# A hand-synchronised kernel for a layer-normalised gated linear recurrence and a ternary feed-forward, with split-precision products and shared PSUM slots and SBUF buffers

A Trainium2 kernel in raw Bass, reviewed for correctness before it was run.

## The reference

~~~python
import numpy as np
import jax
import jax.numpy as jnp
def _softmax(x, axis=-1):
    return jax.nn.softmax(x, axis=axis)
def _gelu(x):
    return jax.nn.gelu(x, approximate=True)
def _silu(x):
    return jax.nn.silu(x)
def _sigmoid(x):
    return jax.nn.sigmoid(x)
def _layernorm(x, axis=-1, eps=1e-05):
    m = jnp.mean(x, axis=axis, keepdims=True)
    v = jnp.var(x, axis=axis, keepdims=True)
    return (x - m) / jnp.sqrt(v + eps)
def _scatter_add(tgt, idx, src, axis=0):
    return tgt.at[idx].add(src)
def _segment_sum(src, seg, n):
    return jax.ops.segment_sum(src, seg, n)
kernel_name = 'mk_prb_d1_jaxref_r8_9d3cb8'
def setup_inputs(seed: int=0):
    np.random.seed(seed)
    _w = jnp.asarray
    def _L0_attn_setup():
        import jax, jax.numpy as jnp
        import numpy as np
        B, T, D, L, K = (4, 256, 256, 256, 4)
        def _reference_tuple_inner(x, w_y, b_y, w_x, b_x, conv_w, conv_b, a_param, w_ig, b_ig, w_ag, b_ag, w_out, b_out):
            Tn = x.shape[1]
            y = jax.nn.gelu(jnp.einsum('btd,dl->btl', x, w_y) + b_y, approximate=False)
            xb = jnp.einsum('btd,dl->btl', x, w_x) + b_x
            xp = jnp.pad(xb, ((0, 0), (K - 1, 0), (0, 0)))
            conv = conv_b
            for k in range(K):
                conv = conv + conv_w[k] * xp[:, k:k + Tn]
            gate_x = jax.nn.sigmoid(jnp.einsum('btl,lm->btm', conv, w_ig) + b_ig)
            gate_a = jax.nn.sigmoid(jnp.einsum('btl,lm->btm', conv, w_ag) + b_ag)
            log_a = -8.0 * gate_a * jax.nn.softplus(a_param)
            a = jnp.exp(log_a)
            mult = jnp.sqrt(1.0 - jnp.exp(2.0 * log_a))
            reset = (jnp.arange(Tn) == 0)[None, :, None]
            a = jnp.where(reset, 0.0, a)
            mult = jnp.where(reset, 1.0, mult)
            nx = gate_x * conv * mult
            def step(h, inp):
                a_t, x_t = inp
                h = a_t * h + x_t
                return (h, h)
            h0 = jnp.zeros((x.shape[0], a.shape[-1]), x.dtype)
            hn, hs = jax.lax.scan(step, h0, (a.transpose(1, 0, 2), nx.transpose(1, 0, 2)))
            h_seq = hs.transpose(1, 0, 2)
            out = jnp.einsum('btl,ld->btd', h_seq * y, w_out) + b_out
            return (out, hn)
        key = jax.random.key(seed)
        ks = jax.random.split(key, 12)
        s = 0.02
        f32 = jnp.float32
        return {'x': jax.random.normal(ks[0], (B, T, D), f32), 'w_y': jax.random.normal(ks[1], (D, L), f32) * s, 'b_y': jnp.zeros((L,), f32), 'w_x': jax.random.normal(ks[2], (D, L), f32) * s, 'b_x': jnp.zeros((L,), f32), 'conv_w': jax.random.normal(ks[3], (K, L), f32) * s, 'conv_b': jnp.zeros((L,), f32), 'a_param': jax.random.uniform(ks[4], (L,), f32, 0.5, 4.0), 'w_ig': jax.random.normal(ks[5], (L, L), f32) * s, 'b_ig': jnp.zeros((L,), f32), 'w_ag': jax.random.normal(ks[6], (L, L), f32) * s, 'b_ag': jnp.zeros((L,), f32), 'w_out': jax.random.normal(ks[7], (L, D), f32) * s, 'b_out': jnp.zeros((D,), f32)}
    _L0_attn_in = _L0_attn_setup()
    def _L0_ffn_setup():
        import jax, jax.numpy as jnp
        import numpy as np
        D_MODEL = 256
        HIDDEN = int(2 * D_MODEL * 4 / 3)
        def ternary_quant(w):
            s = jnp.mean(jnp.abs(w))
            q = jnp.clip(jnp.round(w / s), -1.0, 1.0) * s
            return w + jax.lax.stop_gradient(q - w)
        key = jax.random.key(seed)
        k0, k1, k2, k3 = jax.random.split(key, 4)
        x = jax.random.normal(k0, (4, 512, D_MODEL), dtype=jnp.float32)
        std_in = 1.0 / np.sqrt(D_MODEL)
        std_h = 1.0 / np.sqrt(HIDDEN)
        w1 = jax.random.uniform(k1, (HIDDEN, D_MODEL), jnp.float32, -std_in, std_in)
        w3 = jax.random.uniform(k2, (HIDDEN, D_MODEL), jnp.float32, -std_in, std_in)
        w2 = jax.random.uniform(k3, (D_MODEL, HIDDEN), jnp.float32, -std_h, std_h)
        return {'x': x, 'w1': w1, 'w3': w3, 'w2': w2}
    _L0_ffn_in = _L0_ffn_setup()
    _d = {'L0_attn_x': _L0_attn_in['x'], 'L0_attn_w_y': _L0_attn_in['w_y'], 'L0_attn_b_y': _L0_attn_in['b_y'], 'L0_attn_w_x': _L0_attn_in['w_x'], 'L0_attn_b_x': _L0_attn_in['b_x'], 'L0_attn_conv_w': _L0_attn_in['conv_w'], 'L0_attn_conv_b': _L0_attn_in['conv_b'], 'L0_attn_a_param': _L0_attn_in['a_param'], 'L0_attn_w_ig': _L0_attn_in['w_ig'], 'L0_attn_b_ig': _L0_attn_in['b_ig'], 'L0_attn_w_ag': _L0_attn_in['w_ag'], 'L0_attn_b_ag': _L0_attn_in['b_ag'], 'L0_attn_w_out': _L0_attn_in['w_out'], 'L0_attn_b_out': _L0_attn_in['b_out'], 'L0_ffn_w1': _L0_ffn_in['w1'], 'L0_ffn_w3': _L0_ffn_in['w3'], 'L0_ffn_w2': _L0_ffn_in['w2']}
    _x0 = _d['L0_attn_x']
    _d['L0_attn_x'] = jax.random.normal(jax.random.fold_in(jax.random.key(seed), 1), (2, 512, 256), dtype=_x0.dtype)
    del _x0
    return _d
def reference(L0_attn_x, L0_attn_w_y, L0_attn_b_y, L0_attn_w_x, L0_attn_b_x, L0_attn_conv_w, L0_attn_conv_b, L0_attn_a_param, L0_attn_w_ig, L0_attn_b_ig, L0_attn_w_ag, L0_attn_b_ag, L0_attn_w_out, L0_attn_b_out, L0_ffn_w1, L0_ffn_w3, L0_ffn_w2):
    def _L0_attn_ref(x, w_y, b_y, w_x, b_x, conv_w, conv_b, a_param, w_ig, b_ig, w_ag, b_ag, w_out, b_out):
        import jax, jax.numpy as jnp
        import numpy as np
        B, T, D, L, K = (4, 256, 256, 256, 4)
        def _reference_tuple_inner(x, w_y, b_y, w_x, b_x, conv_w, conv_b, a_param, w_ig, b_ig, w_ag, b_ag, w_out, b_out):
            Tn = x.shape[1]
            y = jax.nn.gelu(jnp.einsum('btd,dl->btl', x, w_y) + b_y, approximate=False)
            xb = jnp.einsum('btd,dl->btl', x, w_x) + b_x
            xp = jnp.pad(xb, ((0, 0), (K - 1, 0), (0, 0)))
            conv = conv_b
            for k in range(K):
                conv = conv + conv_w[k] * xp[:, k:k + Tn]
            gate_x = jax.nn.sigmoid(jnp.einsum('btl,lm->btm', conv, w_ig) + b_ig)
            gate_a = jax.nn.sigmoid(jnp.einsum('btl,lm->btm', conv, w_ag) + b_ag)
            log_a = -8.0 * gate_a * jax.nn.softplus(a_param)
            a = jnp.exp(log_a)
            mult = jnp.sqrt(1.0 - jnp.exp(2.0 * log_a))
            reset = (jnp.arange(Tn) == 0)[None, :, None]
            a = jnp.where(reset, 0.0, a)
            mult = jnp.where(reset, 1.0, mult)
            nx = gate_x * conv * mult
            def step(h, inp):
                a_t, x_t = inp
                h = a_t * h + x_t
                return (h, h)
            h0 = jnp.zeros((x.shape[0], a.shape[-1]), x.dtype)
            hn, hs = jax.lax.scan(step, h0, (a.transpose(1, 0, 2), nx.transpose(1, 0, 2)))
            h_seq = hs.transpose(1, 0, 2)
            out = jnp.einsum('btl,ld->btd', h_seq * y, w_out) + b_out
            return (out, hn)
        return _reference_tuple_inner(x, w_y, b_y, w_x, b_x, conv_w, conv_b, a_param, w_ig, b_ig, w_ag, b_ag, w_out, b_out)[0]
    def _L0_ffn_ref(x, w1, w3, w2):
        import jax, jax.numpy as jnp
        import numpy as np
        D_MODEL = 256
        HIDDEN = int(2 * D_MODEL * 4 / 3)
        def ternary_quant(w):
            s = jnp.mean(jnp.abs(w))
            q = jnp.clip(jnp.round(w / s), -1.0, 1.0) * s
            return w + jax.lax.stop_gradient(q - w)
        w1q = ternary_quant(w1)
        w3q = ternary_quant(w3)
        w2q = ternary_quant(w2)
        h1 = jnp.einsum('bsd,hd->bsh', x, w1q)
        h3 = jnp.einsum('bsd,hd->bsh', x, w3q)
        g = jax.nn.silu(h1) * h3
        return jnp.einsum('bsh,dh->bsd', g, w2q)
    x = L0_attn_x
    xn = _layernorm(x, axis=-1)
    x = x + _L0_attn_ref(xn, L0_attn_w_y, L0_attn_b_y, L0_attn_w_x, L0_attn_b_x, L0_attn_conv_w, L0_attn_conv_b, L0_attn_a_param, L0_attn_w_ig, L0_attn_b_ig, L0_attn_w_ag, L0_attn_b_ag, L0_attn_w_out, L0_attn_b_out) + _L0_ffn_ref(xn, L0_ffn_w1, L0_ffn_w3, L0_ffn_w2)
    return x
_drawn_inputs = setup_inputs
def setup_inputs(seed=0):
    import zlib
    import numpy as np
    out = dict(_drawn_inputs(seed))
    spreads = {'L0_attn_b_y': (0.0, 0.8),
     'L0_attn_b_x': (0.0, 0.8),
     'L0_attn_conv_b': (0.0, 0.8),
     'L0_attn_b_ig': (0.0, 0.8),
     'L0_attn_b_ag': (0.0, 0.8),
     'L0_attn_b_out': (0.0, 0.299)}
    factors = {'L0_attn_w_y': 8.0,
     'L0_attn_w_x': 8.0,
     'L0_attn_conv_w': 8.0,
     'L0_attn_a_param': 8.0,
     'L0_attn_w_ig': 8.0,
     'L0_attn_w_ag': 8.0,
     'L0_attn_w_out': 8.0,
     'L0_ffn_w1': 4.091,
     'L0_ffn_w3': 3.604,
     'L0_ffn_w2': 3.605}
    for name, (base, spread) in spreads.items():
        noise = np.random.default_rng([zlib.crc32(name.encode()), seed]).standard_normal(out[name].shape)
        drawn = base * np.exp(spread * noise) if base else spread * noise
        out[name] = jnp.asarray(drawn.astype(out[name].dtype))
    for name, factor in factors.items():
        out[name] = (out[name] * factor).astype(out[name].dtype)
    return out
~~~

## The kernel

A first version; none has passed the check yet.

The kernel normalises two sequences of 512 tokens, then runs the recurrent branch (GELU gate, causal convolution, two gates, scan, output projection) and the ternary-quantised SwiGLU branch on one core. Each dense product is split into a rounded high part and a residual low part, so that float32r matmuls keep near-fp32 accuracy. Both branches and all hidden chunks accumulate in one PSUM output tile per sequence. Four two-bank PSUM slots and several SBUF buffers are shared over time, and every reuse is ordered by explicit semaphores so that five engines overlap.

~~~python
from contextlib import ExitStack
import concourse.bass as bass
from concourse import mybir
P = 128
SEQS, SEQ = 2, 512
TOKENS = SEQS * SEQ
D = 256
HIDDEN = 682
TAPS = 4
KC = D // P
TILES = SEQ // P
FULL = HIDDEN // P
TAIL = HIDDEN - FULL * P
HALF = 64
W3_AT = FULL * P + HALF
W13 = W3_AT + HIDDEN
EPS = 1e-5
WEIGHTS = D * HIDDEN
MAGIC = 1.5 * 2.0 ** 23
B_Y, B_X, CONV_B, A_PARAM, B_IG, B_AG, CONV_W = (KC * i for i in range(7))
PARAMS = CONV_W + KC * TAPS
WX, WY, WIG, WAG, WOUT = range(5)
def build(nc: bass.Bass, x, dense, w13t, w2t, params, b_out, out):
    f32, f32r, bf16 = mybir.dt.float32, mybir.dt.float32r, mybir.dt.bfloat16
    ALU, ACT = mybir.AluOpType, mybir.ActivationFunctionType
    x_dram = x.rearrange("(s t p) d -> s p t d", s=SEQS, p=P)
    out_dram = out.rearrange("(s t p) d -> s p t d", s=SEQS, p=P)
    ctx = ExitStack()
    with ctx:
        def sb(name, shape, dt=f32):
            return ctx.enter_context(nc.sbuf_tensor(name, shape, dt))
        def sem(name):
            return ctx.enter_context(nc.semaphore(name))
        x_sb = sb("x_sb", [P, SEQS, TILES, D])
        xn_y = sb("xn_y", [P, SEQS * TILES * D])
        xn = xn_y[:, :].rearrange("p (s t d) -> p s t d", s=SEQS, t=TILES)
        y = xn_y[:, :].rearrange("p (s c n) -> p s c n", s=SEQS, c=KC)
        xt_hi = sb("xt_hi", [P, SEQS, KC, SEQ], f32r)
        xt_lo = sb("xt_lo", [P, SEQS, KC, SEQ], f32r)
        w_raw = sb("w_raw", [P, 5, KC, D])
        w_hi = sb("w_hi", [P, 5, KC, D], f32r)
        w_lo = sb("w_lo", [P, 5, KC, D], f32r)
        w13_raw = sb("w13_raw", [P, KC, W13])
        w13_q = sb("w13_q", [P, KC, W13], f32r)
        below = sb("below", [P, KC, W13], bf16)
        w2_raw = sb("w2_raw", [P, FULL + 1, D])
        w2_q = sb("w2_q", [P, FULL + 1, D], f32r)
        xb = sb("xb", [P, SEQS, KC, TAPS - 1 + SEQ])
        conv = sb("conv", [P, SEQS, KC, SEQ])
        conv_hi = sb("conv_hi", [P, SEQS, KC, SEQ], f32r)
        conv_lo = sb("conv_lo", [P, SEQS, KC, SEQ], f32r)
        tx = sb("tx", [P, SEQS, KC, SEQ])
        ta = sb("ta", [P, SEQS, KC, SEQ])
        g_hi = sb("g_hi", [P, FULL, SEQS, SEQ], f32r)
        g_lo = sb("g_lo", [P, FULL, SEQS, SEQ], f32r)
        gt = sb("gt", [P, SEQS, SEQ], f32r)
        gt_hi = sb("gt_hi", [P, SEQS, SEQ], f32r)
        RING = 3
        par = sb("par", [P, PARAMS])
        half_b = sb("half_b", [P, 2 * KC])
        a_rate = sb("a_rate", [P, KC])
        sp_e = sb("sp_e", [P, 3, KC])
        b_out_bc = sb("b_out_bc", [P, D])
        ident = sb("ident", [P, P])
        ones = sb("ones", [P, P])
        stats = sb("stats", [P, SEQS, TILES, 6])
        mv = sb("mv", [P, SEQS, TILES, 2])
        ln = sb("ln", [P, 8, SEQS, TILES])
        V, LOG, R0, SQ, VSQ, RSTD, SHIFT = range(7)
        abs_sum = sb("abs_sum", [P, 4])
        thr = sb("thr", [P, 2, 2])
        scale = sb("scale", [P, 3])
        inv_s2 = sb("inv_s2", [P, 1])
        quarter = sb("quarter", [P, 1])
        s32 = sb("s32", [P, 1])
        w_flat = w_raw[:, :, :, :].rearrange("p m c n -> p (m c n)")
        silu = w_flat[:, 0:RING * SEQ].rearrange("p (r n) -> p r n", r=RING)
        silu_t = w_flat[:, RING * SEQ:RING * SEQ + TOKENS]
        w13_flat = w13_raw[:, :, :].rearrange("p c n -> p (c n)")
        g = w13_flat[:, 0:RING * SEQ].rearrange("p (r n) -> p r n", r=RING)
        g_t = w13_flat[:, RING * SEQ:RING * SEQ + TOKENS]
        slot = [ctx.enter_context(nc.psum_tensor(f"slot{i}", [P, 2, SEQ], f32)) for i in range(4)]
        T_SLOT, X_SLOT, Y_SLOT = (0, 1), (2, 3), (0, 1)
        SUM_SLOT = 2
        H_SLOT = ((2, 3, 0, 3, 0), (1, 2, 3, 1, 2))
        TAIL_SLOT = 1
        GX_SLOT, GA_SLOT = (1, 2), (2, 3)
        O_SLOT = (0, 3)
        sums = slot[SUM_SLOT][:, 0, 0:3]
        x_loaded = [sem(f"x_loaded{s}") for s in range(SEQS)]
        w_loaded = [sem(f"w_loaded{m}") for m in range(5)]
        w1_loaded, w3_loaded = sem("w1_loaded"), sem("w3_loaded")
        w2_loaded = sem("w2_loaded")
        par_loaded, b_out_loaded = sem("par_loaded"), sem("b_out_loaded")
        out_stored = sem("out_stored")
        consts_set, ident_set, pads_set = sem("consts_set"), sem("ident_set"), sem("pads_set")
        quarter_set = sem("quarter_set")
        gaps_set = sem("gaps_set")
        stats_set, mv_set, v_set = sem("stats_set"), sem("mv_set"), sem("v_set")
        log_set, r0_set, rstd_step, norm_set = sem("log_set"), sem("r0_set"), sem("rstd_step"), sem("norm_set")
        xn_set, xt_psum, xt_hi_set, xt_lo_set = sem("xn_set"), sem("xt_psum"), sem("xt_hi_set"), sem("xt_lo_set")
        w_hi_set = sem("w_hi_set")
        w_lo_set = sem("w_lo_set")
        sp_abs, sp_exp, sp_log, sp_relu, rate_set, half_b_set = (
            sem("sp_abs"), sem("sp_exp"), sem("sp_log"), sem("sp_relu"), sem("rate_set"), sem("half_b_set"))
        abs13_set, abs2_set, sum13_psum, sum2_psum = (
            sem("abs13_set"), sem("abs2_set"), sem("sum13_psum"), sem("sum2_psum"))
        thr_set, scale2_set, s2_ready = sem("thr_set"), sem("scale2_set"), sem("s2_ready")
        below_set, w13_q_set, w2_round, w2_q_set = sem("below_set"), sem("w13_q_set"), sem("w2_round"), sem("w2_q_set")
        xb_psum, xb_set = sem("xb_psum"), sem("xb_set")
        tap_set, tap_step, conv_set = sem("tap_set"), sem("tap_step"), sem("conv_set")
        conv_hi_set, conv_lo_set = sem("conv_hi_set"), sem("conv_lo_set")
        y_psum, y_set = sem("y_psum"), sem("y_set")
        gx_psum, ga_psum, tx_set, ta_set = sem("gx_psum"), sem("ga_psum"), sem("tx_set"), sem("ta_set")
        a_set, a2_set, mult_set, mult0_set = sem("a_set"), sem("a2_set"), sem("mult_set"), sem("mult0_set")
        nx_step, nx_set, h_set, hy_set = sem("nx_step"), sem("nx_set"), sem("h_set"), sem("hy_set")
        hy_hi_set, hy_lo_set = sem("hy_hi_set"), sem("hy_lo_set")
        h_psum, silu_set, g_set, g_hi_set, g_lo_set = (
            sem("h_psum"), sem("silu_set"), sem("g_set"), sem("g_hi_set"), sem("g_lo_set"))
        t_psum, silu_t_set, g_t_set, gt_hi_set, gt_lo_set = (
            sem("t_psum"), sem("silu_t_set"), sem("g_t_set"), sem("gt_hi_set"), sem("gt_lo_set"))
        x_res_set, o_psum, o_set = sem("x_res_set"), sem("o_psum"), sem("o_set")
        HJ = [(s, j) for s in range(SEQS) for j in range(FULL)]
        block = ctx.enter_context(nc.Block())
        @block.sync
        def _(sp):
            def square(m):
                sp.dma_start(w_raw[:, m], dense[m].rearrange("(c p) n -> p c n", p=P)).then_inc(w_loaded[m], 16)
            sp.dma_start(x_sb[:, 0], x_dram[0]).then_inc(x_loaded[0], 16)
            square(WX)
            sp.dma_start(x_sb[:, 1], x_dram[1]).then_inc(x_loaded[1], 16)
            w13_dram = w13t.rearrange("(c p) n -> p c n", p=P)
            sp.dma_start(w13_raw[:, :, 0:HIDDEN], w13_dram[:, :, 0:HIDDEN]).then_inc(w1_loaded, 16)
            sp.dma_start(w13_raw[:, :, W3_AT:W13], w13_dram[:, :, HIDDEN:2 * HIDDEN]).then_inc(w3_loaded, 16)
            square(WY)
            sp.dma_start(w2_raw[:, 0:FULL], w2t[0:FULL * P].rearrange("(j p) n -> p j n", p=P)).then_inc(w2_loaded, 16)
            sp.wait_ge(gaps_set, 2)
            sp.dma_start(w2_raw[0:TAIL, FULL], w2t[FULL * P:HIDDEN]).then_inc(w2_loaded, 16)
            sp.dma_start(w2_raw[HALF:HALF + TAIL, FULL], w2t[FULL * P:HIDDEN]).then_inc(w2_loaded, 16)
            square(WIG)
            square(WAG)
            square(WOUT)
            for s in range(SEQS):
                for i in range(2):
                    sp.wait_ge(o_set, 2 * s + i + 1)
                    t = slice(i * TILES // 2, (i + 1) * TILES // 2)
                    sp.dma_start(out_dram[s][:, t], x_sb[:, s, t]).then_inc(out_stored, 16)
            sp.wait_ge(out_stored, 16 * 2 * SEQS)
        @block.gpsimd
        def _(pool):
            nc.gpsimd.memset(ident[:, :], 0.0).then_inc(consts_set, 1)
            nc.gpsimd.memset(w13_raw[:, :, HIDDEN:W3_AT], 0.0).then_inc(gaps_set, 1)
            nc.gpsimd.memset(w2_raw[:, FULL, :], 0.0).then_inc(gaps_set, 1)
            pool.wait_ge(consts_set, 1)
            nc.gpsimd.affine_select(out=ident[:, :], in_=ident[:, :], compare_op=ALU.not_equal, fill=1.0, base=0,
                                    pattern=[[-1, P]], channel_multiplier=1).then_inc(ident_set, 1)
            nc.gpsimd.memset(ones[:, :], 1.0).then_inc(consts_set, 1)
            nc.gpsimd.memset(abs_sum[:, 3:4], 0.0).then_inc(consts_set, 1)
            nc.gpsimd.memset(xb[:, :, :, 0:TAPS - 1], 0.0).then_inc(pads_set, 1)
            nc.gpsimd.memset(gt[:, :, :].bitcast(f32), 0.0).then_inc(pads_set, 1)
            def square_lo(m):
                pool.wait_ge(w_hi_set, m + 1)
                nc.gpsimd.tensor_tensor(w_lo[:, m], w_raw[:, m], w_hi[:, m].bitcast(f32), ALU.subtract).then_inc(w_lo_set, 1)
            def newest_tap(s):
                for c in range(KC):
                    pool.wait_ge(xb_set, KC * s + c + 1)
                    k = TAPS - 1
                    nc.gpsimd.tensor_scalar(conv[:, s, c], xb[:, s, c, k:k + SEQ],
                                            par[:, CONV_W + KC * k + c:CONV_W + KC * k + c + 1],
                                            par[:, CONV_B + c:CONV_B + c + 1], ALU.mult, ALU.add).then_inc(tap_set, 1)
            def residual(s):
                pool.wait_ge(xn_set, TILES * (s + 1))
                pool.wait_ge(b_out_loaded, 16)
                for t in range(TILES):
                    nc.gpsimd.tensor_tensor(x_sb[:, s, t], x_sb[:, s, t], b_out_bc[:, :], ALU.add).then_inc(x_res_set, 1)
            def lo_of_conv(s):
                pool.wait_ge(conv_hi_set, s + 1)
                nc.gpsimd.tensor_tensor(conv_lo[:, s], conv[:, s], conv_hi[:, s].bitcast(f32), ALU.subtract).then_inc(conv_lo_set, 1)
            def lo_of_g(n):
                s, j = HJ[n]
                pool.wait_ge(g_hi_set, n + 1)
                nc.gpsimd.tensor_tensor(g_lo[:, j, s], g[:, n % RING], g_hi[:, j, s].bitcast(f32), ALU.subtract).then_inc(g_lo_set, 1)
            square_lo(WX)
            square_lo(WY)
            pool.wait_ge(par_loaded, 16)
            newest_tap(0)
            newest_tap(1)
            square_lo(WIG)
            square_lo(WAG)
            square_lo(WOUT)
            pool.wait_ge(scale2_set, 2)
            nc.gpsimd.tensor_scalar(w2_raw[:, :, :], w2_raw[:, :, :], inv_s2[:, 0:1], MAGIC, ALU.mult, ALU.add).then_inc(w2_round, 1)
            pool.wait_ge(w2_round, 1)
            nc.gpsimd.tensor_scalar(w2_raw[:, :, :], w2_raw[:, :, :], MAGIC + 1.0, MAGIC - 1.0, ALU.min, ALU.max).then_inc(w2_round, 1)
            pool.wait_ge(w2_round, 2)
            nc.gpsimd.tensor_scalar(w2_q[:, :, :], w2_raw[:, :, :], 1.0, -MAGIC, ALU.mult, ALU.add).then_inc(w2_q_set, 1)
            lo_of_conv(0)
            lo_of_g(0)
            lo_of_g(1)
            lo_of_g(2)
            lo_of_conv(1)
            lo_of_g(3)
            lo_of_g(4)
            residual(0)
            residual(1)
            for n in range(FULL, 2 * FULL):
                lo_of_g(n)
        @block.scalar
        def _(act):
            act.dma_start(par[:, :], params).then_inc(par_loaded, 16)
            act.dma_start(b_out_bc[:, :], b_out.partition_broadcast(P)).then_inc(b_out_loaded, 16)
            def square_hi(m):
                act.wait_ge(w_loaded[m], 16)
                nc.scalar.activation(w_hi[:, m], w_raw[:, m], ACT.Copy).then_inc(w_hi_set, 1)
            act.wait_ge(par_loaded, 16)
            a_par = par[:, A_PARAM:A_PARAM + KC]
            nc.scalar.activation(sp_e[:, 0], a_par, ACT.Abs).then_inc(sp_abs, 1)
            act.wait_ge(sp_abs, 1)
            nc.scalar.activation(sp_e[:, 1], sp_e[:, 0], ACT.Exp, scale=-1.0).then_inc(sp_exp, 1)
            act.wait_ge(sp_exp, 1)
            nc.scalar.activation(sp_e[:, 2], sp_e[:, 1], ACT.Ln, bias=1.0).then_inc(sp_log, 1)
            for s in range(SEQS):
                act.wait_ge(v_set, s + 1)
                nc.scalar.activation(ln[:, LOG, s], ln[:, V, s], ACT.Ln).then_inc(log_set, 1)
                act.wait_ge(log_set, s + 1)
                nc.scalar.activation(ln[:, R0, s], ln[:, LOG, s], ACT.Exp, scale=-0.5).then_inc(r0_set, 1)
            square_hi(WX)
            def xt_hi_of(s):
                act.wait_ge(xt_psum, s + 1)
                nc.scalar.activation(xt_hi[:, s], slot[T_SLOT[s]][:, :, :], ACT.Copy).then_inc(xt_hi_set, 1)
            junk_a = tx[:, :, :, :].rearrange("p s c n -> p (s c n)")
            junk_b = ta[:, :, :, :].rearrange("p s c n -> p (s c n)")
            junk_c = g_hi[:, :, :, :].rearrange("p j s n -> p (j s n)")
            def abs_sum_of(src, chunks, junk, col, done):
                parts, n = src.shape[0], src.shape[-1]
                out = junk[0:parts, 0:chunks * n]
                if chunks > 1:
                    out = out.rearrange("p (c n) -> p c n", c=chunks)
                nc.scalar.activation(out, src, ACT.Abs, accum_out=abs_sum[0:parts, col:col + 1]).then_inc(done, 1)
            xt_hi_of(0)
            xt_hi_of(1)
            act.wait_ge(w1_loaded, 16)
            abs_sum_of(w13_raw[:, :, 0:HIDDEN], KC, junk_a, 0, abs13_set)
            act.wait_ge(w3_loaded, 16)
            abs_sum_of(w13_raw[:, :, W3_AT:W13], KC, junk_b, 1, abs13_set)
            square_hi(WY)
            def xb_of(s):
                act.wait_ge(pads_set, 1)
                act.wait_ge(xb_psum, s + 1)
                for c in range(KC):
                    nc.scalar.activation(xb[:, s, c, TAPS - 1:], slot[X_SLOT[s]][:, c], ACT.Identity,
                                         bias=par[:, B_X + c:B_X + c + 1]).then_inc(xb_set, 1)
            xb_of(0)
            act.wait_ge(w2_loaded, 48)
            act.wait_ge(consts_set, 3)
            abs_sum_of(w2_raw[:, 0:FULL, :], FULL, junk_c, 2, abs2_set)
            abs_sum_of(w2_raw[0:TAIL, FULL, :], 1, junk_c[:, FULL * D:], 3, abs2_set)
            xb_of(1)
            square_hi(WIG)
            square_hi(WAG)
            square_hi(WOUT)
            for s in range(SEQS):
                act.wait_ge(y_psum, s + 1)
                for c in range(KC):
                    nc.scalar.activation(y[:, s, c], slot[Y_SLOT[s]][:, c], ACT.Gelu,
                                         bias=par[:, B_Y + c:B_Y + c + 1]).then_inc(y_set, 1)
            def silu_of(n):
                s, j = HJ[n]
                act.wait_ge(h_psum, n + 1)
                if n >= RING:
                    act.wait_ge(g_set, n - RING + 1)
                nc.scalar.activation(silu[:, n % RING], slot[H_SLOT[s][j]][:, 0], ACT.Silu,
                                     scale=scale[:, 0:1]).then_inc(silu_set, 1)
            def g_hi_of(n):
                s, j = HJ[n]
                act.wait_ge(g_set, n + 1)
                nc.scalar.activation(g_hi[:, j, s], g[:, n % RING], ACT.Copy).then_inc(g_hi_set, 1)
            def conv_hi_of(s):
                act.wait_ge(conv_set, KC * (s + 1))
                nc.scalar.activation(conv_hi[:, s], conv[:, s], ACT.Copy).then_inc(conv_hi_set, 1)
            def gates(s):
                act.wait_ge(half_b_set, 1)
                act.wait_ge(gx_psum, s + 1)
                for c in range(KC):
                    nc.scalar.activation(tx[:, s, c], slot[GX_SLOT[s]][:, c], ACT.Tanh,
                                         scale=0.5, bias=half_b[:, c:c + 1]).then_inc(tx_set, 1)
                act.wait_ge(ga_psum, s + 1)
                for c in range(KC):
                    nc.scalar.activation(ta[:, s, c], slot[GA_SLOT[s]][:, c], ACT.Tanh,
                                         scale=0.5, bias=half_b[:, KC + c:KC + c + 1]).then_inc(ta_set, 1)
            act.wait_ge(w_lo_set, WIG + 1)
            silu_of(0)
            silu_of(1)
            g_hi_of(0)
            silu_of(2)
            conv_hi_of(0)
            g_hi_of(1)
            g_hi_of(2)
            conv_hi_of(1)
            gates(0)
            silu_of(3)
            silu_of(4)
            g_hi_of(3)
            g_hi_of(4)
            act.wait_ge(t_psum, 1)
            act.wait_ge(w_lo_set, WOUT + 1)
            nc.scalar.activation(silu_t[HALF:HALF + TAIL], slot[TAIL_SLOT][0:TAIL].rearrange("p s n -> p (s n)"), ACT.Silu,
                                 scale=scale[0:TAIL, 0:1]).then_inc(silu_t_set, 1)
            gates(1)
            act.wait_ge(g_t_set, 1)
            act.wait_ge(pads_set, 2)
            nc.scalar.activation(gt[0:TAIL].rearrange("p s n -> p (s n)"), g_t[HALF:HALF + TAIL], ACT.Copy).then_inc(gt_hi_set, 1)
            nc.scalar.activation(gt_hi[HALF:HALF + TAIL].rearrange("p s n -> p (s n)"), g_t[HALF:HALF + TAIL], ACT.Copy).then_inc(gt_hi_set, 1)
            act.wait_ge(rate_set, 2)
            for s in range(SEQS):
                for c in range(KC):
                    act.wait_ge(ta_set, KC * s + c + 1)
                    nc.scalar.activation(ta[:, s, c], ta[:, s, c], ACT.Exp, scale=a_rate[:, c:c + 1],
                                         bias=a_rate[:, c:c + 1]).then_inc(a_set, 1)
            for s in range(SEQS):
                act.wait_ge(a_set, KC * (s + 1))
                act.wait_ge(mult0_set, s + 1)
                nc.scalar.activation(xb[:, s, :, TAPS:], ta[:, s, :, 1:], ACT.Square).then_inc(a2_set, 1)
            act.wait_ge(quarter_set, 1)
            for s in range(SEQS):
                act.wait_ge(a2_set, s + 1)
                nc.scalar.activation(xb[:, s, :, TAPS:], xb[:, s, :, TAPS:], ACT.Sqrt, scale=-0.25, bias=quarter[:, 0:1]).then_inc(mult_set, 1)
            for n in range(FULL, 2 * FULL):
                silu_of(n)
                if n > FULL:
                    g_hi_of(n - 1)
                if n == FULL + 2:
                    act.wait_ge(hy_set, 1)
                    nc.scalar.activation(conv_hi[:, 0], tx[:, 0], ACT.Copy).then_inc(hy_hi_set, 1)
            g_hi_of(2 * FULL - 1)
            act.wait_ge(hy_set, 2)
            nc.scalar.activation(conv_hi[:, 1], tx[:, 1], ACT.Copy).then_inc(hy_hi_set, 1)
        @block.vector
        def _(dve):
            nc.vector.memset(quarter[:, :], 0.25).then_inc(quarter_set, 1)
            def statistics(s):
                dve.wait_ge(x_loaded[s], 16)
                for t in range(TILES):
                    nc.vector.bn_stats(stats[:, s, t], x_sb[:, s, t]).then_inc(stats_set, 1)
                for t in range(TILES):
                    dve.wait_ge(stats_set, TILES * s + t + 1)
                    nc.vector.bn_aggr(mv[:, s, t], stats[:, s, t]).then_inc(mv_set, 1)
                dve.wait_ge(mv_set, TILES * (s + 1))
                nc.vector.tensor_scalar(ln[:, V, s], mv[:, s, :, 1], EPS, None, ALU.add).then_inc(v_set, 1)
            def normalise(s):
                dve.wait_ge(r0_set, s + 1)
                k = 3 * s
                nc.vector.tensor_tensor(ln[:, SQ, s], ln[:, R0, s], ln[:, R0, s], ALU.mult).then_inc(rstd_step, 1)
                dve.wait_ge(rstd_step, k + 1)
                nc.vector.scalar_tensor_tensor(out=ln[:, VSQ, s], in0=ln[:, SQ, s], scalar=-0.5, in1=ln[:, V, s],
                                               op0=ALU.mult, op1=ALU.mult).then_inc(rstd_step, 1)
                dve.wait_ge(rstd_step, k + 2)
                nc.vector.scalar_tensor_tensor(out=ln[:, RSTD, s], in0=ln[:, VSQ, s], scalar=1.5, in1=ln[:, R0, s],
                                               op0=ALU.add, op1=ALU.mult).then_inc(rstd_step, 1)
                dve.wait_ge(rstd_step, k + 3)
                for t in range(TILES):
                    nc.vector.tensor_scalar(xn[:, s, t], x_sb[:, s, t], mv[:, s, t, 0:1], ln[:, RSTD, s, t:t + 1],
                                            ALU.subtract, ALU.mult).then_inc(xn_set, 1)
            def xt_lo_of(s):
                dve.wait_ge(xt_hi_set, s + 1)
                nc.vector.tensor_tensor(xt_lo[:, s], slot[T_SLOT[s]][:, :, :], xt_hi[:, s].bitcast(f32), ALU.subtract).then_inc(xt_lo_set, 1)
            statistics(0)
            normalise(0)
            statistics(1)
            normalise(1)
            dve.wait_ge(sp_log, 1)
            nc.vector.scalar_tensor_tensor(out=a_rate[:, :], in0=par[:, A_PARAM:A_PARAM + KC], scalar=0.0, in1=sp_e[:, 2],
                                           op0=ALU.max, op1=ALU.add).then_inc(rate_set, 1)
            nc.vector.tensor_scalar(half_b[:, :], par[:, B_IG:B_IG + 2 * KC], 0.5, None, ALU.mult).then_inc(half_b_set, 1)
            dve.wait_ge(rate_set, 1)
            nc.vector.tensor_scalar(a_rate[:, :], a_rate[:, :], -4.0, None, ALU.mult).then_inc(rate_set, 1)
            xt_lo_of(0)
            xt_lo_of(1)
            dve.wait_ge(sum13_psum, 1)
            nc.vector.tensor_scalar(thr[:, 0], sums[:, 0:2], 0.5 / WEIGHTS, None, ALU.mult).then_inc(thr_set, 1)
            nc.vector.tensor_scalar(thr[:, 1], sums[:, 0:2], -0.5 / WEIGHTS, None, ALU.mult).then_inc(thr_set, 1)
            nc.vector.tensor_scalar(scale[:, 0:2], sums[:, 0:2], 1.0 / WEIGHTS, None, ALU.mult).then_inc(thr_set, 1)
            dve.wait_ge(thr_set, 2)
            dve.wait_ge(gaps_set, 1)
            parts = (slice(0, W3_AT), slice(W3_AT, W13))
            for i, cols in enumerate(parts):
                nc.vector.tensor_scalar(below[:, :, cols], w13_raw[:, :, cols], thr[:, 1, i:i + 1], None, ALU.is_lt).then_inc(below_set, 1)
            for i, cols in enumerate(parts):
                dve.wait_ge(below_set, i + 1)
                nc.vector.scalar_tensor_tensor(out=w13_q[:, :, cols], in0=w13_raw[:, :, cols], scalar=thr[:, 0, i:i + 1],
                                               in1=below[:, :, cols], op0=ALU.is_gt, op1=ALU.subtract).then_inc(w13_q_set, 1)
            dve.wait_ge(sum2_psum, 1)
            nc.vector.tensor_scalar(scale[:, 2:3], sums[:, 2:3], 1.0 / WEIGHTS, None, ALU.mult).then_inc(s2_ready, 1)
            dve.wait_ge(s2_ready, 1)
            dve.wait_ge(thr_set, 3)
            nc.vector.reciprocal(inv_s2[:, :], scale[:, 2:3]).then_inc(scale2_set, 1)
            nc.vector.tensor_tensor(s32[:, :], scale[:, 1:2], scale[:, 2:3], ALU.mult).then_inc(scale2_set, 1)
            def convolve(s):
                for i in range(1, TAPS):
                    k = TAPS - 1 - i
                    for c in range(KC):
                        if i == 1:
                            dve.wait_ge(tap_set, KC * s + c + 1)
                        else:
                            dve.wait_ge(tap_step, KC * (TAPS - 2) * s + KC * (i - 2) + c + 1)
                        nc.vector.scalar_tensor_tensor(
                            out=conv[:, s, c], in0=xb[:, s, c, k:k + SEQ],
                            scalar=par[:, CONV_W + KC * k + c:CONV_W + KC * k + c + 1],
                            in1=conv[:, s, c], op0=ALU.mult, op1=ALU.add).then_inc(conv_set if i == TAPS - 1 else tap_step, 1)
                dve.wait_ge(conv_set, KC * (s + 1))
                nc.vector.memset(xb[:, s, :, TAPS - 1:TAPS], 0.5).then_inc(mult0_set, 1)
            def g_of(n):
                s, j = HJ[n]
                if n == 0:
                    dve.wait_ge(scale2_set, 2)
                dve.wait_ge(silu_set, n + 1)
                if n >= RING:
                    dve.wait_ge(g_lo_set, n - RING + 1)
                nc.vector.scalar_tensor_tensor(out=g[:, n % RING], in0=silu[:, n % RING], scalar=s32[:, 0:1],
                                               in1=slot[H_SLOT[s][j]][:, 1], op0=ALU.mult, op1=ALU.mult).then_inc(g_set, 1)
            def gated_input(s):
                dve.wait_ge(tx_set, KC * (s + 1))
                nc.vector.scalar_tensor_tensor(out=tx[:, s], in0=tx[:, s], scalar=1.0, in1=conv[:, s],
                                               op0=ALU.add, op1=ALU.mult).then_inc(nx_step, 1)
            def recurrence(s):
                dve.wait_ge(mult_set, s + 1)
                dve.wait_ge(nx_step, s + 1)
                nc.vector.tensor_tensor(tx[:, s], tx[:, s], xb[:, s, :, TAPS - 1:], ALU.mult).then_inc(nx_set, 1)
                dve.wait_ge(nx_set, s + 1)
                for c in range(KC):
                    nc.vector.tensor_tensor_scan(tx[:, s, c], ta[:, s, c], tx[:, s, c], 0.0, ALU.mult, ALU.add).then_inc(h_set, 1)
                dve.wait_ge(h_set, KC * (s + 1))
                dve.wait_ge(y_set, KC * (s + 1))
                nc.vector.tensor_tensor(tx[:, s], tx[:, s], y[:, s], ALU.mult).then_inc(hy_set, 1)
            def lo_of_hy(s):
                dve.wait_ge(hy_hi_set, s + 1)
                nc.vector.tensor_tensor(conv_lo[:, s], tx[:, s], conv_hi[:, s].bitcast(f32), ALU.subtract).then_inc(hy_lo_set, 1)
            def output(s):
                for i in range(2):
                    dve.wait_ge(o_psum, 2 * s + i + 1)
                    dve.wait_ge(x_res_set, TILES * (s + 1))
                    t = slice(i * TILES // 2, (i + 1) * TILES // 2)
                    nc.vector.tensor_tensor(x_sb[:, s, t], slot[O_SLOT[s]][:, i].rearrange("p (t d) -> p t d", d=D), x_sb[:, s, t], ALU.add).then_inc(o_set, 1)
            convolve(0)
            g_of(0)
            g_of(1)
            convolve(1)
            g_of(2)
            gated_input(0)
            g_of(3)
            g_of(4)
            dve.wait_ge(silu_t_set, 1)
            nc.vector.scalar_tensor_tensor(out=g_t[HALF:HALF + TAIL], in0=silu_t[HALF:HALF + TAIL], scalar=s32[HALF:HALF + TAIL, 0:1],
                                           in1=slot[TAIL_SLOT][HALF:HALF + TAIL].rearrange("p s n -> p (s n)"), op0=ALU.mult, op1=ALU.mult).then_inc(g_t_set, 1)
            gated_input(1)
            dve.wait_ge(gt_hi_set, 2)
            nc.vector.tensor_tensor(gt[HALF:HALF + TAIL].rearrange("p s n -> p (s n)"), g_t[HALF:HALF + TAIL],
                                    gt_hi[HALF:HALF + TAIL].rearrange("p s n -> p (s n)").bitcast(f32), ALU.subtract).then_inc(gt_lo_set, 1)
            recurrence(0)
            g_of(5)
            g_of(6)
            recurrence(1)
            g_of(7)
            lo_of_hy(0)
            g_of(8)
            g_of(9)
            lo_of_hy(1)
            output(0)
            output(1)
        @block.tensor
        def _(pe):
            def transposes(s):
                for t in range(TILES):
                    pe.wait_ge(xn_set, TILES * s + t + 1)
                    for c in range(KC):
                        mm = nc.tensor.transpose(slot[T_SLOT[s]][:, c, t * P:(t + 1) * P], xn[:, s, t, c * P:(c + 1) * P], ident[:, :])
                mm.then_inc(xt_psum, 1)
            def dense_product(dst, m, hi, lo, done):
                for o in range(KC):
                    cols = slice(o * P, (o + 1) * P)
                    terms = [(w_hi, hi), (w_hi, lo), (w_lo, hi)]
                    for i, (w, v) in enumerate(terms):
                        for c in range(KC):
                            mm = nc.tensor.matmul(dst[:, o], w[:, m, c, cols], v[:, c], start=(i == 0 and c == 0),
                                                  stop=(i == len(terms) - 1 and c == KC - 1))
                mm.then_inc(done, 1)
            def hidden(n):
                s, j = HJ[n]
                for o, col in enumerate((j * P, W3_AT + TAIL + j * P)):
                    for c in range(KC):
                        for v in (xt_hi, xt_lo):
                            mm = nc.tensor.matmul(slot[H_SLOT[s][j]][:, o], w13_q[:, c, col:col + P], v[:, s, c],
                                                  start=(c == 0 and v is xt_hi), stop=(c == KC - 1 and v is xt_lo))
                mm.then_inc(h_psum, 1)
            def hidden_tail():
                for s in range(SEQS):
                    for c in range(KC):
                        for v in (xt_hi, xt_lo):
                            mm = nc.tensor.matmul(slot[TAIL_SLOT][:, s], w13_q[:, c, FULL * P:(FULL + 1) * P], v[:, s, c],
                                                  start=(c == 0 and v is xt_hi), stop=(c == KC - 1 and v is xt_lo))
                mm.then_inc(t_psum, 1)
            def out_tile(s, t):
                return slot[O_SLOT[s]][:, t // 2, (t % 2) * D:(t % 2 + 1) * D]
            def down(s):
                for j in range(FULL + 1):
                    if j < FULL:
                        pe.wait_ge(g_lo_set, FULL * s + j + 1)
                    else:
                        pe.wait_ge(gt_lo_set, 1)
                    for t in range(TILES):
                        rows = slice(t * P, (t + 1) * P)
                        if j < FULL:
                            for v in (g_hi, g_lo):
                                nc.tensor.matmul(out_tile(s, t), v[:, j, s, rows], w2_q[:, j], start=(j == 0 and t % 2 == 0 and v is g_hi),
                                                 stop=False, skip_group_check=True)
                        else:
                            nc.tensor.matmul(out_tile(s, t), gt[:, s, rows], w2_q[:, j], start=False, stop=False, skip_group_check=True)
            def project(s):
                pe.wait_ge(w_lo_set, WOUT + 1)
                pe.wait_ge(hy_lo_set, s + 1)
                for t in range(TILES):
                    rows = slice(t * P, (t + 1) * P)
                    terms = [(conv_hi, w_hi), (conv_lo, w_hi), (conv_hi, w_lo)]
                    for i, (v, w) in enumerate(terms):
                        for c in range(KC):
                            mm = nc.tensor.matmul(out_tile(s, t), v[:, s, c, rows], w[:, WOUT, c], start=False,
                                                  stop=(i == len(terms) - 1 and c == KC - 1), skip_group_check=True)
                    if t % 2:
                        mm.then_inc(o_psum, 1)
            pe.wait_ge(ident_set, 1)
            transposes(0)
            transposes(1)
            for s in range(SEQS):
                pe.wait_ge(w_lo_set, WX + 1)
                pe.wait_ge(xt_lo_set, s + 1)
                dense_product(slot[X_SLOT[s]], WX, xt_hi[:, s], xt_lo[:, s], xb_psum)
            pe.wait_ge(consts_set, 3)
            pe.wait_ge(abs13_set, 2)
            pe.wait_ge(xb_set, KC)
            nc.tensor.matmul(sums[:, 0:2], ones[:, :], abs_sum[:, 0:2], start=True, stop=True).then_inc(sum13_psum, 1)
            pe.wait_ge(w_lo_set, WY + 1)
            dense_product(slot[Y_SLOT[0]], WY, xt_hi[:, 0], xt_lo[:, 0], y_psum)
            pe.wait_ge(abs2_set, 2)
            pe.wait_ge(thr_set, 3)
            for i in range(2):
                mm = nc.tensor.matmul(sums[:, 2:3], ones[:, :], abs_sum[:, 2 + i:3 + i], start=(i == 0), stop=(i == 1))
            mm.then_inc(sum2_psum, 1)
            dense_product(slot[Y_SLOT[1]], WY, xt_hi[:, 1], xt_lo[:, 1], y_psum)
            pe.wait_ge(w13_q_set, 2)
            pe.wait_ge(scale2_set, 2)
            hidden(0)
            pe.wait_ge(xb_set, 2 * KC)
            hidden(1)
            pe.wait_ge(y_set, KC)
            hidden(2)
            pe.wait_ge(w_lo_set, WAG + 1)
            def gate_products(s):
                pe.wait_ge(conv_lo_set, s + 1)
                if s == 0:
                    pe.wait_ge(y_set, 2 * KC)
                else:
                    pe.wait_ge(ta_set, KC)
                dense_product(slot[GX_SLOT[s]], WIG, conv_hi[:, s], conv_lo[:, s], gx_psum)
                pe.wait_ge(g_set, 1 if s == 0 else 4)
                dense_product(slot[GA_SLOT[s]], WAG, conv_hi[:, s], conv_lo[:, s], ga_psum)
            gate_products(0)
            pe.wait_ge(g_set, 2)
            hidden(3)
            pe.wait_ge(g_set, 3)
            hidden(4)
            pe.wait_ge(tx_set, KC)
            hidden_tail()
            gate_products(1)
            pe.wait_ge(g_set, 5)
            pe.wait_ge(w2_q_set, 1)
            down(0)
            pe.wait_ge(g_t_set, 1)
            hidden(5)
            pe.wait_ge(tx_set, 2 * KC)
            hidden(6)
            pe.wait_ge(ta_set, 2 * KC)
            hidden(7)
            pe.wait_ge(g_set, 6)
            hidden(8)
            pe.wait_ge(g_set, 7)
            hidden(9)
            project(0)
            pe.wait_ge(g_set, 8)
            down(1)
            project(1)
def kernel(L0_attn_x, L0_attn_w_y, L0_attn_b_y, L0_attn_w_x, L0_attn_b_x, L0_attn_conv_w, L0_attn_conv_b,
           L0_attn_a_param, L0_attn_w_ig, L0_attn_b_ig, L0_attn_w_ag, L0_attn_b_ag, L0_attn_w_out, L0_attn_b_out,
           L0_ffn_w1, L0_ffn_w3, L0_ffn_w2):
    import numpy as np
    import concourse.bacc as bacc
    from concourse.bass_utils import run_bass_kernel_spmd
    x = np.ascontiguousarray(L0_attn_x)
    w3t = np.asarray(L0_ffn_w3).T
    vectors = [L0_attn_b_y, L0_attn_b_x, L0_attn_conv_b, L0_attn_a_param, L0_attn_b_ig, L0_attn_b_ag, *L0_attn_conv_w]
    arrays = {
        "x": x.reshape(TOKENS, D),
        "dense": np.stack([L0_attn_w_x, L0_attn_w_y, L0_attn_w_ig, L0_attn_w_ag, L0_attn_w_out]),
        "w13t": np.concatenate([np.asarray(L0_ffn_w1).T, w3t[:, FULL * P:], w3t[:, :FULL * P]], axis=1),
        "w2t": np.asarray(L0_ffn_w2).T,
        "params": np.stack(vectors).reshape(len(vectors) * KC, P).T,
        "b_out": np.asarray(L0_attn_b_out),
    }
    arrays = {k: np.ascontiguousarray(v) for k, v in arrays.items()}
    nc = bacc.Bacc("TRN2", target_bir_lowering=False, num_devices=1)
    aps = [nc.dram_tensor(k, v.shape, mybir.dt.from_np(v.dtype), kind="ExternalInput").ap() for k, v in arrays.items()]
    out = nc.dram_tensor("out", (TOKENS, D), mybir.dt.float32, kind="ExternalOutput").ap()
    build(nc, *aps, out)
    result = run_bass_kernel_spmd(nc, [arrays], core_ids=[0])
    return result.results[0]["out"].reshape(x.shape)
~~~

## The check

The check is the build for the chip, then a run in the instruction-level simulator with its race detector on. The run must end, and the outputs must be finite and agree with the reference within bounds. The ways it can end:

A. it passes
B. a data race: two accesses to the same memory (SBUF, PSUM or DRAM) that nothing orders, a PSUM bank conflict among them
C. a semaphore race: a wait that different increments can meet, or an increment or clear that is not ordered with a wait and can change what the wait sees
D. deadlock or hang: instructions wait on each other for ever, whether the build finds the cycle, the simulator stops, or the run times out
E. NaN or inf turns up in an output or on the way
F. wrong values: finite, but they differ from the reference by more than the check allows
G. a read of memory that was never written or still holds another tile's data, or an access out of bounds
H. the build refuses the kernel: no space, an operand or instruction that the hardware rules do not allow, or a check of the builder such as low-precision accumulation
I. the chip stops the program with an error

## The review, before the run

**PSUM slots (highest risk).** Four slots of two banks fill all eight banks, so every handover counts.
- Slot 0: transposes(0), Y(0), hidden 2, hidden 4, output 0. The guards are `xt_lo_set` 2, `y_set` 2, `g_set` 3, `g_set` 5.
- Slot 1: transposes(1), Y(1), GX(0), tail, hidden 5, hidden 8. The guards are `xt_lo_set` 2, `y_set` 4, `tx_set` 2, `g_t_set` 1, `g_set` 6.
- Slot 2: X(0), sums, hidden 0, GA(0), GX(1), hidden 6, hidden 9. The guards are `xb_set` 2, `scale2_set` 2, `g_set` 1, `ta_set` 2, `tx_set` 4, `g_set` 7.
- Slot 3: X(1), hidden 1, hidden 3, GA(1), hidden 7, output 1. The guards are `xb_set` 4, `g_set` 2, `g_set` 4, `ta_set` 4, `g_set` 8.

Each guard covers the last reader. `g_of` follows `silu_of` through `silu_set`, so `g_set` covers both ACT and DVE. The second sums product waits `thr_set` 3, after the DVE reads of that bank.

**Accumulation flags.** Two 256-column tiles share a bank in `out_tile`. `start` is set only for even `t` at `j == 0` on `g_hi`. By the Trainium skill's PSUM page, that clears the written-bits of the whole bank, so the first write of the odd tile overwrites and later writes add. DVE reads a bank only after odd `t` increments `o_psum`, while PE moves on to the other bank.

**SBUF aliases.**
- `silu` lies over the raw WX, WY and WIG weights and waits `w_lo_set` 3. `silu_t` lies over WAG and WOUT and waits 5.
- `g` and `g_t` lie over `w13_raw`. Its last read signals `w13_q_set`, which reaches DVE through PE and ACT.
- `y` lies over `xn`, whose only readers are transposes that precede `y_psum` on PE.
- The `tx`, `ta` and `g_hi` junk writes precede the sums products, and every later write depends on those.
- `conv_hi` and `conv_lo` are rewritten after `ga_psum`.
- `xb` is rewritten after `mult0_set`, which follows every tap.

**Rings of three.** `silu_of(n)` waits `g_set` n-2. `g_of(n)` waits `g_lo_set` n-2, and the Pool read there follows ACT's `g_hi` read. All counters rise in order 0 to 9 on one engine.

**Same-engine dependencies.** The statistics, rstd, softplus, tap, w2 rounding, square and sqrt, and scan chains each carry a wait. `tap_step` runs 1 to 4 and then 5 to 8, matching `KC * (TAPS - 2) * s + KC * (i - 2) + c + 1`.

**DMA counts.** `w2_loaded` is waited only at 48 and `out_stored` only at 64, so no partial count is used.

**Deadlock.** The five programs were walked together. The tightest stretch is `down(0)` waiting on `gt_lo_set`. That needs `gates(1)`, already fed by `gate_products(1)`, which stands earlier on PE. `recurrence(0)` needs `mult_set` 1, which ACT reaches before `silu_of(5)`. No cycle appears.

**Layout.** The w3 columns begin at 704, those of the full chunks at 704+42 = 746. The tail product covers columns 640 to 767, so w1 rows land on partitions 0-41 and w3 rows on 64-105. `w2_raw[:, FULL]` holds its 42 rows twice, so one `gt` matmul adds the high and low parts; the rest is zeroed behind `gaps_set` 2 and `pads_set` 2. Partition starts are 0 or 64.

**Space.** The tensors total about 204,600 bytes per partition. The usable figure on the skill's SBUF page is about 208 KiB, or 212,992 bytes.

**Numerics.** `MAGIC` ±1 is exact in fp32 and rounds to even as `jnp.round` does. `is_gt` minus `below` gives the ternary value with strict thresholds. Half of tanh plus one gives the sigmoid, and `xb` holds half of `mult` with 0.5 at t=0. The scan starts from 0, which reproduces the reset. The sqrt argument stays non-negative because `a` is at most 1.

**Least trusted place.** `memset(gt[:, :, :].bitcast(f32), 0.0)` writes plain fp32 zeros into a tensor that a float32r matmul reads. The values are exact, but an operand rule about rounded producers could object. Nothing shown states such a rule.

Chances: A 81%, B 4%, C 1%, D 2%, E 1%, F 4%, G 1%, H 5%, I 1%.
Forecast: A

## The result

The version passed the check.

## Why

The kernel passed: the build accepted it, the simulator ended, the race detector raised nothing, and the values agreed. No earlier try or reduced run is shown, so every slip below is not run and rests on reading the code.

**Shared PSUM slots.** PE overwrites a slot only after the last reader's semaphore. Slot 2 is the busiest: X(0), the weight sums, `hidden(0)`, GA(0), GX(1), `hidden(6)`, `hidden(9)`.
- The sums product waits `pe.wait_ge(xb_set, KC)`, so ACT has finished reading X(0).
- `hidden(0)` waits `pe.wait_ge(scale2_set, 2)`, after DVE's last read of `sums`.
- GA(0) waits `g_set` 1, GX(1) waits `ta_set` 2, `hidden(6)` waits `tx_set` 4 and `hidden(9)` waits `g_set` 7.

Counting `g_set` as n+1 for chunk n, 7 means chunk 6, which held slot 2. A wait of 6 before `hidden(9)` would leave PE unordered with DVE's read of chunk 6.

**Two output tiles in one bank.** `start=(j == 0 and t % 2 == 0 and v is g_hi)` clears the written-bits of the whole bank once, before either tile is written. The odd tile's first write then overwrites, and later writes add. With `start` on odd tiles as well, the bits of the even tile's columns would be cleared, and its `j == 1` product would replace its `j == 0` sum.

**Aliased SBUF.** `silu` covers `w_flat` columns 0 to 1535, which are raw WX, WY and WIG; ACT waits `act.wait_ge(w_lo_set, WIG + 1)` first. `silu_t` covers columns 1536 to 2559, WAG and WOUT, behind `act.wait_ge(w_lo_set, WOUT + 1)`. A lower count at the first wait would let `silu_of(2)` write over raw WIG while Pool may still be subtracting from it. WOUT is also ordered by another path: `lo_of_conv(0)` follows `square_lo(WOUT)` on Pool, and its signal reaches ACT through PE's gate products before `silu_t` is written.

**Rings of three.** `silu_of(n)` waits `g_set` n-2 and `g_of(n)` waits `g_lo_set` n-2. Pool's read of `g` itself follows ACT's read through `g_hi_set`, so one semaphore covers both readers.

**The tail chunk.** Columns 640 to 767 of `w13_q` put the w1 rows on partitions 0 to 41 and the w3 rows on 64 to 105. Columns 746 to 767 fall on partitions 106 to 127, which nobody reads from the tail slot. The unused rows of `gt` and of `w2_raw[:, FULL, :]` are zeroed, behind `pads_set` 2 and `gaps_set` 2, so the full-height product adds zeros. Without the memset of `gt` the matmul would read bytes never written, and without the other one Pool's rounding of `w2_raw` would.

The same care covers `abs_sum[:, 3:4]`. ACT fills 42 of its partitions, but the `ones` product reads 128, so the memset is needed, and `act.wait_ge(consts_set, 3)` orders ACT's write after it.

**Numerics.** With `a_rate` at -4 times softplus, `ta` becomes exp(-8 · sigmoid · softplus). `xb` then holds 0.5 · sqrt(1 - a²), or 0.5 at t = 0, and that half completes the sigmoid started by `1 + tanh`. Scan initial value 0.0 makes the first `a` irrelevant, as the reference's reset does. The ternary scales are not lost: `scale[:, 0:1]` enters the Silu and `s32` carries the other two.

**Progress.** `down(0)` waits on `gt_lo_set`, whose chain runs through `gates(1)`. The products that feed it, `gate_products(1)`, stand before `down(0)` on PE.

The pass does not say which waits are necessary or how near the values came to the bound. Some waits, such as `dve.wait_ge(gaps_set, 1)`, name one of two Pool increments and rely on Pool completing them in order; the detector accepted this.

## On a chip

The Trainium skill's page "ScalarE: Activation LUTs" gives sqrt a generation budget of 65536 ULP and exp one of 400. Nothing shown settles how the chip rounds `ACT.Copy` into float32r, or whether Pool rounds `mult` before adding `MAGIC`, as the w2 rounding expects. No chip run is shown.

## The review in hindsight

The forecast was right. What decided it was the per-slot list of tenants, with a named guard and count for each handover, together with the finding that `start` is set "only for even `t` at `j == 0` on `g_hi`". Those cover the slot handovers, which the review rated the highest risk, and the banks that two output tiles share.

The place it trusted least, the fp32 memset of `gt` through `bitcast(f32)`, turned out to be accepted by the build. The space sum of about 204,600 bytes also checks out when the tensors are added up.

Two parts were thinner than the rest. "The five programs were walked together" is backed by only one worked stretch and the `mult_set` remark. The case of waits that count below the total of a semaphore with several Pool increments, such as `gaps_set` 1 and `pads_set` 1, was not discussed, although letter C was dismissed at 1%. Neither changed the outcome.

## What to carry to other kernels

When PSUM slots or SBUF buffers pass between several tenants, list the tenants of each in program order and check that every new writer is ordered after every reader of the previous tenant, at the right count. When two accumulation groups with disjoint columns are open at once in one PSUM bank on the same partitions, check that the clearing flag is set only on the first matmul issued there, since it clears the written-bits of the whole bank on the quadrants it writes and a mistake can give wrong numbers without an error. When a partial tile feeds a full-height matmul, check that every remaining row is zeroed and that the zeroing is ordered before the fill.
